# A change to a kernel

A Trainium2 kernel in raw Bass. Each change is traced through the code before it is run; then its result is given, and at the end why.

## The inputs

From the reference program:

~~~python
kernel_name = 'mk_seq_preln_d2_jaxref_r8_e9e58f'
~~~

The reference program's inputs, by name, type and shape:

~~~text
L0_attn_x: float32 [16, 256, 128]
L0_attn_Wq: float32 [128, 128]
L0_attn_bq: float32 [128]
L0_attn_Wk: float32 [128, 128]
L0_attn_bk: float32 [128]
L0_attn_Wv: float32 [128, 128]
L0_attn_bv: float32 [128]
L0_attn_Wg: float32 [128, 128]
L0_attn_bg: float32 [128]
L0_attn_Wo: float32 [128, 128]
L0_attn_bo: float32 [128]
L0_attn_gamma: float32 [128]
L0_attn_beta: float32 [128]
L0_ffn_gate_w: float32 [128, 64]
L0_ffn_gate_b: float32 [64]
L0_ffn_w1: float32 [64, 128, 512]
L0_ffn_b1: float32 [64, 512]
L0_ffn_w2: float32 [64, 512, 128]
L0_ffn_b2: float32 [64, 128]
L1_attn_W_kv_down: float32 [128, 128]
L1_attn_W_k_up: float32 [128, 128]
L1_attn_W_v_up: float32 [128, 128]
L1_attn_W_q: float32 [128, 128]
L1_attn_W_q_rope: float32 [128, 32]
L1_attn_W_k_rope: float32 [128, 32]
L1_attn_W_o: float32 [128, 128]
L1_ffn_Wr: float32 [8, 128]
L1_ffn_W1: float32 [8, 512, 128]
L1_ffn_W2: float32 [8, 128, 256]
~~~

## The kernel

This version passes the check below. Parts that the changes do not touch are left out, as marked.

~~~python
from contextlib import ExitStack
import numpy as np
import concourse.bass as bass
from concourse import mybir
ALU = mybir.AluOpType
ACT = mybir.ActivationFunctionType
AX = mybir.AxisListType
F32 = mybir.dt.float32
BF16 = mybir.dt.bfloat16
U32 = mybir.dt.uint32
U8 = mybir.dt.uint8
F16 = mybir.dt.float16
# ... lines 13 to 16 left out
GT = 4
GN = GT * P
NG = NT // GT
GB = GN // T
LEVELS = [1, 2, 4, 8, 16, 32, 64]
NL = len(LEVELS)
EPS = 1e-5
NLP = NL + 1
NM = NL - 1
HB = P // 2
# ... lines 27 to 70 left out
    def end(self, last=None):
        last = self.n if last is None else last
        assert self.k == last, (self.k, last)
def after(g, n):
    return not isinstance(g, int) or g >= n
# ... lines 76 to 81 left out
def steps(eng, stages, ahead=0, leave=0):
    lags = 1 + max(k for _, k in stages)
    def step(j, p, there):
        for stage, k in stages:
            if there(k):
                stage(Group(j, p, k))
    full = lags // 2 + ahead
    for s in range(2 * full):
        step(s // 2, s % 2, lambda k: 0 <= s - k)
    with eng.Fori(full, NG // 2) as j:
        for p in range(2):
            step(j, p, lambda k: True)
    for s in range(NG, NG + lags - 1 - leave):
        step(s // 2, s % 2, lambda k: s - k < NG)
# ... lines 96 to 101 left out
def build(nc, x, first_w, first_b, w1, b1t, w2, b2, second_w, W1t, W2t, out, const, masks, rope):
    with ExitStack() as ctx:
# ... lines 104 to 113 left out
        bank = [pairbank[i // 2][:, i % 2 * 512:(i % 2 + 1) * 512] for i in range(4)]
# ... lines 115 to 122 left out
        mask_sb = sb("mask_sb", [P, NM, GT * HB // 2], U8)
# ... lines 124 to 145 left out
        diag_m = sb("diag_m", [P, HB])
# ... lines 147 to 162 left out
        AS = eb("AS", [P, GT * HB])
        xnT = eb("xnT", [P, GN])
        Q = eb("Q", [P, 2, GN])
        K = eb("K", [P, 2, GN])
# ... lines 167 to 273 left out
        s_qe, s_ge, s_ve_ = sem("s_qe"), sem("s_ge"), sem("s_vev")
        s_lev, s_upd, s_aev = sem("s_lev"), sem("s_upd"), sem("s_aev")
# ... lines 276 to 331 left out
        def _(sp):
# ... lines 333 to 402 left out
            steps(sp, slots_of, 1)
# ... lines 404 to 439 left out
        def _(pool):
# ... lines 441 to 444 left out
            def scale_shift(i, grp):
                g = grp.g
                mine = slice(None), bass.ds(g * GT, GT)
                scale, shift = (rs0[mine], nb0[mine]) if i == 0 else (rs[:, i, :], nb[:, i, :])
# ... lines 449 to 457 left out
            def products(grp):
                g, p = grp.g, grp.par
                pool.wait_ge(s_ge, g + 1)
                if after(g, 2):
                    pool.wait_ge(s_upd, (g - 1) * NLP)
                link = Chain(pool, c_G, g, NL - 1)
# ... lines 464 to 483 left out
            steps(pool, [(lambda grp: scale_shift(0, grp), 0), (beta, 3), (lambda grp: scale_shift(1, grp), 3),
# ... lines 485 to 536 left out
            steps(pool, [(power4, NOW + 1), (gather0, 0), (power3, 1), (scatter1, NOW + 1)], 1, leave=1)
# ... lines 538 to 557 left out
        def _(act):
            act.wait_ge(s_const, 16 * NCONST)
            def norm_in(grp):
                act.wait_ge(s_xnTp, grp.g + 1)
                act.activation(xnT[:], bank[0][:], ACT.Copy).then_inc(s_xnT, 1)
            def queries_keys(grp):
                g, p = grp.g, grp.par
                act.wait_ge(s_q, g + 1)
                act.activation(Q[:, p], bank[1][:], ACT.Identity, bias=bq_c)
                act.wait_ge(s_k, g + 1)
                act.activation(K[:, p], bank[0][:], ACT.Identity, bias=bk_c).then_inc(s_qe, 1)
            def gate(grp):
                act.wait_ge(s_g, grp.g + 1)
                act.activation(G[:, grp.par], bank[1][:], ACT.Sigmoid, bias=bg_c).then_inc(s_ge, 1)
            def cross(grp):
                act.wait_ge(s_cross, grp.g + 1)
                act.activation(AXT[:], bank[4][:, 0:GB * P].rearrange("p (b n) -> p b n", b=GB), ACT.Copy).then_inc(s_axt, 1)
            def assembled(grp):
                g = grp.g
                act.wait_ge(s_ins, g + 1)
                if after(g, 2):
                    act.wait_ge(s_av, g - 1)
                act.activation(AD[:, grp.par], bank[2][:], ACT.Copy).then_inc(s_ad, 1)
            def attended(grp):
                act.wait_ge(s_av, grp.g + 1)
                act.activation(OT[:], bank[3][:], ACT.Copy).then_inc(s_ot, 1)
            def state_values(grp):
                g = grp.g
                act.wait_ge(s_v, g + 1)
                if after(g, 2):
                    act.wait_ge(s_av, g - 1)
                act.activation(V[:, grp.par].rearrange("p t d -> p (t d)"), bank[3][:], ACT.Copy).then_inc(s_ve_, 1)
            def router_in0(grp):
                act.wait_ge(s_xfTp, grp.g + 1)
                act.activation(xfT[:], router_bank(grp.g)[:], ACT.Copy).then_inc(s_xfT, 1)
            def logits0(grp):
                act.wait_ge(s_lg, grp.g + 1)
                act.activation(lg[:].rearrange("p t e -> p (t e)"), router_bank(grp.g)[:, 0:GT * E0], ACT.Copy).then_inc(s_lgc, 1)
            def tile_of(g, t):
                return X[:, bass.ds(g * GT + t, 1), :].rearrange("p o d -> p (o d)")
            def first_norm(grp, dst):
                g = grp.g
                stands_alone(act)
                for t in range(GT):
                    last = act.activation(dst[:, t, :], tile_of(g, t), ACT.Identity, bias=nb0[:, bass.ds(g * GT + t, 1)],
                                          scale=rs0[:, bass.ds(g * GT + t, 1)])
                return last
            def norm(grp):
                g, p = grp.g, grp.par
                act.wait_ge(s_rs[0], NRS * (g + 1))
                if after(g, 2):
                    act.wait_ge(s_xnTp, g - 1)
                first_norm(grp, xn[:, p]).then_inc(s_xn, 1)
            def norm_again(grp):
                if after(grp.g, 1):
                    act.wait_ge(s_wo, grp.g)
                first_norm(grp, xb).then_inc(s_xb, 1)
            def post_norm(grp):
                g = grp.g
                act.wait_ge(s_rs[1], NRS * (g + 1))
                for t in range(GT):
                    last = act.activation(Y[:, t, :], bank[4][:, t * P:(t + 1) * P], ACT.Identity, bias=nb[:, 1, t:t + 1], scale=rs[:, 1, t:t + 1])
                last.then_inc(s_yn, 1)
            def router_norm(grp):
                g, p = grp.g, grp.par
                act.wait_ge(s_rs[2], NRS * (g + 1))
                if after(g, 2):
                    act.wait_ge(s_xfst[p], 16 * grp.half)
                stands_alone(act)
                for t in range(GT):
                    last = act.activation(xf[:, p, t, :], tile_of(g, t), ACT.Identity, bias=nb[:, 2, t:t + 1], scale=rs[:, 2, t:t + 1])
                last.then_inc(s_xf, 1)
            def named(grp):
                g = grp.g
                act.wait_ge(s_oh, g + 1)
                if after(g, 1):
                    act.wait_ge(s_tbl, g)
                stands_alone(act)
                for t in range(GT):
# ... lines 637 to 644 stand in the diff
            gelus(0, 0)
            gelus(1, 1)
            with act.Fori(1, NPAIR // 2) as j:
                for p in range(2):
                    gelus(2 * j + p, p)
            act.wait_ge(s_gsub, 1)
            act.activation(gates[:], gates[:], ACT.Exp).then_inc(s_gexp, 1)
            act.wait_ge(s_foldp, 1)
            act.activation(wkvdT[:], bank[2][:, 0:P], ACT.Copy).then_inc(s_fold, 1)
            act.wait_ge(s_foldp, 2)
            act.activation(wf[:, 0:2 * P + 2 * DR], bank[3][:, 0:2 * P + 2 * DR], ACT.Copy).then_inc(s_fold, 1)
            def combined_norm(grp):
                act.wait_ge(s_rs[3], 2 * (grp.g + 1))
                if after(grp.g, 1):
                    act.wait_ge(s_xaTp, grp.g)
                stands_alone(act)
                for t in range(GT):
                    last = act.activation(xa[:, t, :], tile_of(grp.g, t), ACT.Identity, bias=nb[:, 3, t:t + 1], scale=rs[:, 3, t:t + 1])
                last.then_inc(s_xa, 1)
            def norm1_in(grp):
                act.wait_ge(s_xaTp, grp.g + 1)
                act.activation(xaT[:], bank[2][:], ACT.Copy).then_inc(s_xaT, 1)
            def rope_upper(grp):
                g = grp.g
                if after(g, 1):
                    for h in range(2):
                        for r in range(RD):
                            act.wait_ge(s_fill[h][r], fill_from[h] + FILLS * g - 16)
                act.wait_ge(s_rot, g + 1)
                act.activation(RR[0:2 * DR, 0], bank[3][0:2 * DR, :], ACT.Copy)
                for c in (1, 2):
                    last = act.activation(RR[c * DR:(c + 1) * DR, 1], bank[3][2 * DR:3 * DR, :], ACT.Copy)
                last.then_inc(s_rh, 1)
            def upper(grp, side):
                if after(grp.g, 1):
                    act.wait_ge(s_parts, 96 * grp.g)
                act.wait_ge((s_q1p, s_kp)[side], grp.g + 1)
                act.activation(qkh[:, side], bank[2][:], ACT.Copy).then_inc((s_qh, s_kh)[side], 1)
            def values_in(grp):
                act.wait_ge(s_v1p, grp.g + 1)
                act.activation(V1[:, grp.par, :, :, 0:HD], bank[2][:].rearrange("p (t h d) -> p t h d", t=GT, h=NH), ACT.Copy).then_inc(s_v1, 1)
            def shift_rows(grp, i):
                g, r = grp.g, i % RD
                act.wait_ge(s_mTp, g * ND + i + 1)
                if after(g, 1) or i >= 2:
                    act.wait_ge(s_shift[(i - 2) % RD], 32 * g + (16 * (1 + (i - 2) // RD) if i >= 2 else 0))
                act.activation(mT[:, i % 2, :], bank[7][0:16, 0:P], ACT.Copy).then_inc(s_mT, 1)
                act.wait_ge(s_mT, g * ND + i + 1)
                act.dma_start(SQ[KM:KS, 2 * r:2 * r + 2, :].bitcast(F32), mT[:, i % 2, :]).then_inc(s_shift[r], 16)
            def exponentials(grp, i, n):
                act.wait_ge(s_st, (grp.g * ND + i) * 4 + n + 1)
                act.activation(PT[:, i % 2, n, :], bank[4 + n % 2][:, P:512], ACT.Exp, scale=SCORE_SCALE).then_inc(s_exp, 1)
            def raw_out(grp, i):
                act.wait_ge(s_pv, grp.g * (ND // 2) + i // 2 + 1)
                act.activation(raw[:], bank[6][:], ACT.Copy).then_inc(s_raw, 1)
            def attended_in(grp):
                act.wait_ge(s_attTp, grp.g + 1)
                act.activation(attT[:], bank[3][:], ACT.Copy).then_inc(s_attT, 1)
            def router_in(grp):
                act.wait_ge(s_xgTp, grp.g + 1)
# ... lines 705 to 721 left out
            steps(act, slots_of, 1, leave=1)
# ... lines 723 to 766 left out
        def _(dve):
# ... lines 768 to 775 left out
            dve.wait_ge(s_cst, 16)
            dve.tensor_copy(iota_b[:], iota_e)
            dve.tensor_tensor(diag_m[:], ident[:, 0:HB], ident[:, HB:P], ALU.add)
            dve.tensor_copy(tri[:], cst[:, 128:256]).then_inc(s_tri, 1)
            dve.wait_ge(s_x, 16)
            def variance(i, link, src):
                sums(i, link, src)
                moments(i, link)
            def sums(i, link, src):
                stands_alone(dve)
                for t in range(GT):
                    last = dve.bn_stats(st[:, i, t, :], src[:, t, :])
                link(last)
            def moments(i, link):
                stands_alone(dve)
                for t in range(GT):
                    last = dve.bn_aggr(mv[:, i, t, :], st[:, i, t, :])
                if i < 3:
                    last.then_inc(s_ve[i], 1)
                    return
                link(last)
                if i < 4:
                    dve.tensor_scalar(nm[:, i, :], mv[:, i, :, 0], -1.0, None, ALU.mult)
                dve.tensor_scalar(ve[:, i, :], mv[:, i, :, 1], EPS, None, ALU.add).then_inc(s_ve[i], 1)
            def normalize(i, grp, src, dst):
                dve.wait_ge(s_rs[i], grp.g + 1)
                for t in range(GT):
                    last = dve.tensor_scalar(dst[:, t, :], src[:, t, :], mv[:, i, t, 0:1], rs[:, i, t:t + 1],
                                             ALU.subtract, ALU.mult)
                return last
            def layernorm(i, grp, link, src, dst):
                variance(i, link, src)
                return normalize(i, grp, src, dst)
            def bias_rows():
                dve.wait_ge(s_const, 16 * NCONST)
                link = Chain(dve, s_tri, 0, 9, first=2)
                link(dve.tensor_copy(b3h[:, 0], b3[:, 0]))
                link(dve.tensor_tensor(b3[:, 1], b3[:, 0], b3h[:, 0], ALU.subtract))
                link(dve.tensor_copy(b3h[:, 1], b3[:, 1]))
                link(dve.tensor_tensor(b3[:, 0], b3[:, 1], b3h[:, 1], ALU.subtract))
                dve.tensor_copy(b3h[:, 2], b3[:, 0])
                link(dve.tensor_scalar(b3h[:, 3], b3h[:, 0], ident[0:3, 0:1], None, ALU.mult))
                for j in (1, 2):
                    link(dve.scalar_tensor_tensor(b3h[:, 3], b3h[:, j], ident[0:3, j:j + 1], b3h[:, 3], ALU.mult, ALU.add))
                link.end()
            def norm_stats(grp):
                g = grp.g
                if after(g, 1):
                    dve.wait_ge(s_xmore, 16)
                    dve.wait_ge(s_rs[0], NRS * g)
                link = Chain(dve, c_F, g, 1)
                variance(0, link, X[:, bass.ds(g * GT, GT), :])
                link.end()
                if isinstance(g, int) and g == 0:
                    bias_rows()
            def diagonal(grp):
                g, p = grp.g, grp.par
                q, k, gg = Q[:, p], K[:, p], G[:, p]
                dve.wait_ge(s_ge, g + 1)
                dve.wait_ge(s_lev, g * NLP + 1)
# ... lines 836 to 842 stand in the diff
                q, k = Q[:, p], K[:, p]
                for lv in range(lo, hi):
                    m = LEVELS[lv - 1]
                    tcur = Tm[lv - 2][:, p] if lv > 1 else G[:, p]
                    dve.wait_ge(s_lev, g * NLP + lv + 1)
                    if lv > 1:
                        dve.wait_ge(c_G, g * (NL - 1) + lv - 1)
                    if m < 64:
                        t3 = tcur.rearrange("p (c two) -> p c two", two=2)
                        dve.tensor_tensor(blocks(q, m)[:, :, 1], blocks(q, m)[:, :, 1],
                                          t3[:, :, 0:1].broadcast_to([P, GN // m // 2, m]), ALU.mult)
                        dve.tensor_tensor(blocks(k, m)[:, :, 0], blocks(k, m)[:, :, 0],
                                          t3[:, :, 1:2].broadcast_to([P, GN // m // 2, m]), ALU.mult).then_inc(s_upd, 1)
                    else:
                        q4 = q.rearrange("p (b s two m) -> p b s two m", b=GB, s=2, two=2)
                        k4 = k.rearrange("p (b s two m) -> p b s two m", b=GB, s=2, two=2)
                        t4 = tcur.rearrange("p (b s two) -> p b s two", b=GB, s=2)
                        dve.tensor_tensor(q4[:, :, 1, 1], q4[:, :, 1, 1], t4[:, :, 1, 0:1].broadcast_to([P, GB, m]), ALU.mult)
                        dve.tensor_tensor(k4[:, :, 0, 0], k4[:, :, 0, 0], t4[:, :, 0, 1:2].broadcast_to([P, GB, m]), ALU.mult
                                          ).then_inc(s_upd, 1)
                    if m < 64:
                        dve.wait_ge(s_aev, g * NL + lv)
                        dve.copy_predicated(blocks(AS[:], m)[:, :, 1], mask_sb[:, lv - 1].rearrange("p (c m) -> p c m", m=m),
                                            blocks(bank[6 - lv % 2][:, 0:GT * HB], m)[:, :, 1]).then_inc(s_aev, 1)
            def post_a(grp):
                g, p = grp.g, grp.par
                link = Chain(dve, c_W, g, 4)
                dve.wait_ge(s_wo, g + 1)
                variance(1, link, bank[4][:].rearrange("p (t n) -> p t n", t=GT))
                link.end(1)
            def post_b(grp):
                g, p = grp.g, grp.par
                link = Chain(dve, c_W, g, 4, first=1)
                dve.wait_ge(s_yn, g + 1)
                link(dve.tensor_tensor(Y[:], Y[:], gamma_b.unsqueeze(1).broadcast_to([P, GT, P]), ALU.mult))
                dve.wait_ge(s_beta, g + 1)
                xt = X[:, bass.ds(g * GT, GT), :]
                link(dve.tensor_tensor(xt, xt, Y[:], ALU.add))
                link.end(3)
            def post_stats(grp):
                link = Chain(dve, c_W, grp.g, 4, first=3)
                variance(2, link, X[:, bass.ds(grp.g * GT, GT), :])
                link.end(4)
            def choose(grp):
                g = grp.g
                link = Chain(dve, c_H, g, 7)
                dve.wait_ge(s_lgc, g + 1)
                stands_alone(dve)
                best = top0[:, bass.ds(g * GT, GT), :]
                for t in range(GT):
                    last = dve.max(best[:, t, :], lg[:, t, :])
                link(last)
                for t in range(GT):
                    last = dve.max_index(ix[:, t, :], best[:, t, :], lg[:, t, :])
                link(last)
                link.end(2)
            def count_chosen(grp):
                g = grp.g
                link = Chain(dve, c_H, g, 7, first=2)
                mine = ix0[:, bass.ds(g * GT, GT), :]
                link(dve.tensor_copy(mine, ix[:, :, 0:K0]))
                link(dve.tensor_tensor(oh[:].rearrange("p t k e -> p (t k) e"), iota_b[:].unsqueeze(1).broadcast_to([P, GT * K0, E0]),
                                       mine.rearrange("p t k -> p (t k)").unsqueeze(2).broadcast_to([P, GT * K0, E0]), ALU.is_equal))
                dve.sem_inc(s_oh, 1)
                link(dve.tensor_tensor(M2[:], oh[:, :, 0], oh[:, :, 1], ALU.add))
                if after(g, 1):
                    dve.wait_ge(s_count, 3 * g)
                dve.tensor_tensor(M0[:], M2[:], oh[:, :, 2], ALU.add).then_inc(s_M, 1)
                link.end(5)
            def place(grp):
                g = grp.g
                link = Chain(dve, c_H, g, 7, first=5)
                pos = pos0[:, bass.ds(g * GT, GT), :]
                dve.wait_ge(s_pos, g + 1)
                link(dve.tensor_tensor(ohp[:], oh[:], router_bank(g)[:, 256:256 + GT * E0].rearrange("p (t e) -> p t e", t=GT).unsqueeze(2)
                                       .broadcast_to([P, GT, K0, E0]), ALU.mult))
                link(dve.tensor_reduce(pos, ohp[:], AX.X, ALU.add))
                dve.tensor_tensor(oa[:].rearrange("p t k e -> p (t k) e"), iota_b[:].unsqueeze(1).broadcast_to([P, GT * K0, CAP]),
                                  pos.rearrange("p t k -> p (t k)").unsqueeze(2).broadcast_to([P, GT * K0, CAP]), ALU.is_equal
                                  ).then_inc(s_oa, 1)
                link.end()
            def slots():
                dve.tensor_scalar(first_slot[:], ix0[:], float(CAP), None, ALU.mult).then_inc(s_oa, 1)
                dve.tensor_scalar(valid[:], pos0[:], float(CAP), None, ALU.is_lt)
                dve.wait_ge(s_oa, NG + 1)
                dve.scalar_tensor_tensor(gslot[:], pos0[:], float(CAP - 1), first_slot[:], ALU.min, ALU.add)
            def tabulate(grp):
                g = grp.g
                dve.wait_ge(s_tbl, g + 1)
                if after(g, 1):
                    dve.wait_ge(s_tadd, g)
# ... lines 934 to 941 stand in the diff
                dve.wait_ge(s_xsTp, pair + 1)
                dve.tensor_copy(xsT[:, i % 2], bank[7 * (i % 2)][:, 0:P]).then_inc(s_xsT, 1)
            def hidden(pair, i):
                dve.wait_ge(s_h, pair + 1)
                dve.tensor_copy(hs[:, i % 2], bank[1 + i % 2][:]).then_inc(s_hs, 1)
            def turn(pair, i):
                p = i % 2
                dve.wait_ge(s_hTp, pair + 1)
                dve.tensor_tensor(hT[:, p].rearrange("p c (e s) -> p c e s", e=2),
                                  bank[3 + p][:].rearrange("p (c e s) -> p c e s", c=HC, e=2),
                                  b1T[:, bass.ds(2 * pair, 2), :].rearrange("p e c -> p c e").unsqueeze(3).broadcast_to([P, HC, 2, CAP]),
                                  ALU.add).then_inc(s_hT, 1)
            def outputs(pair, i, lap):
                q = i % NQ
                dve.wait_ge(s_yp, pair + 1)
                if not (isinstance(lap, int) and lap == 0):
                    dve.wait_ge(s_yo[q], 16 * lap)
                dve.tensor_tensor(ys[:, q], bank[5 + i % 2][:, 0:P],
                                  b2_b[:, bass.ds(pair, 1)].rearrange("p o d -> p (o d)"), ALU.add).then_inc(s_ys, 1)
            def pairs(lap, left=NPAIR):
                for i in range(NQ):
                    pair = lap * NQ + i
                    turn(pair, i)
                    if i + AHEAD < left:
                        hidden(pair + AHEAD, i + AHEAD)
                    if i + AHEAD + 1 < left:
                        tokens_in(pair + AHEAD + 1, i + AHEAD + 1)
                    outputs(pair, i, lap)
            dve.wait_ge(s_b1, 48)
            tokens_in(0, 0)
            tokens_in(1, 1)
            hidden(0, 0)
            tokens_in(2, 2)
            hidden(1, 1)
            pairs(0)
            slots()
            with dve.Fori(1, NPAIR // NQ - 1) as lap:
                pairs(lap)
            pairs(NPAIR // NQ - 1, left=NQ)
            link = Chain(dve, c_T, 0, 8)
            for q in range(NQ):
                dve.wait_ge(s_yo[q], 16 * (NPAIR // NQ))
            dve.memset(onerow[:], 1.0)
            dve.memset(ones8[:], 1.0)
            dve.tensor_copy(identb[:], ident)
            for h in range(2):
                dve.tensor_scalar(maskq[:, h], cst[:, 128:256], MASKED, None, ALU.mult)
            dve.memset(M1[:, :, 0:1], 0.0)
            dve.memset(within1[:, :, 0:1], 0.0)
            dve.memset(within1[:, :, 1:GT + 1], 1.0)
            dve.memset(V1[:], 0.0)
            link(dve.tensor_tensor(Y[:, 0], cst[:, 128:256], ident, ALU.add))
            for h in range(2):
                last = dve.tensor_scalar(maskk[:, h], Y[:, 0], -MASKED, MASKED, ALU.mult, ALU.add)
            link(last)
            link(dve.memset(V1[:, :, :, :, HD:HD + 1], 1.0))
            dve.sem_inc(s_pre, 1)
            link(dve.tensor_tensor(gates[:], top0[:, :, 0:K0], top0[:, :, 0:1].broadcast_to([P, NT, K0]), ALU.subtract))
            dve.sem_inc(s_gsub, 1)
            dve.wait_ge(s_gexp, 1)
# ... lines 1002 to 1020 left out
            def combine(grp, lo, hi):
# ... lines 1022 to 1028 left out
                for k in range(lo, hi):
                    for t in range(GT):
                        xt = X[:, bass.ds(g * GT + t, 1), :].rearrange("p o d -> p (o d)")
                        gate = gates[:, bass.ds(g * GT + t, 1), k:k + 1].rearrange("p o k -> p (o k)")
                        last = dve.scalar_tensor_tensor(xt, R[:, p, t * K0 + k, :], gate, xt, ALU.mult, ALU.add)
# ... lines 1034 to 1163 left out
            def list_tiles(n, t0):
                mine = slice(t0, t0 + n)
# ... lines 1166 to 1168 left out
                dve.tensor_reduce(tl[:, 0, mine], cmp2[:, 0:n], AX.X, ALU.add)
                tiles(dve.tensor_reduce(tl[:, 1, mine], cmp3[:, 0:n], AX.X, ALU.add))
                tiles(dve.scalar_tensor_tensor(tl[:, 1, mine], iota_t[:, 0:n], float(P), tl[:, 1, mine], ALU.mult, ALU.add))
            def name_tiles(n, t0):
                mine = slice(t0, t0 + n)
                tiles(dve.tensor_scalar(tl[:, 0, mine], tl[:, 0, mine], float(E1 - 1), None, ALU.min))
                dve.tensor_copy(tli[:, 0, mine], tl[:, 0, mine])
                tiles(dve.tensor_scalar(tli[:, 1, mine], tl[:, 1, mine], float(E1 * REG - P), None, ALU.min))
# ... lines 1177 to 1207 left out
            steps(dve, slots_of, 1, leave=1)
# ... lines 1209 to 1233 left out
                dve.wait_ge(s_xs[q % NQ1], 16 * (lap * (LAP1 // NQ1) + q // NQ1 + 1))
                if q >= LAP1 or not isinstance(lap, int) or lap:
                    dve.wait_ge(s_yd, t - LAP1 + NQ1 + 1)
                dve.scalar_tensor_tensor(dest[:, q % LAP1:q % LAP1 + 1], xd[:, q % NQ1, P + 1:PX], tl[:, 0, bass.ds(t, 1)],
                                         xd[:, q % NQ1, P:P + 1], ALU.not_equal, ALU.add).then_inc(s_dest, 1)
            def lap_of(lap, left=ND1):
                for q in range(LAP1):
                    t = lap * LAP1 + q
                    d_turn(t, q % 2)
                    if q + AHEAD < left:
                        d_act(t + AHEAD, q % 2)
                    if q + AHEAD + 1 < left:
                        d_dest(t + AHEAD + 1, q + AHEAD + 1, lap)
                    if isinstance(t, int) and t in among:
                        among[t](last)
            among = {1: output_sums, 2: output_moments, 5: output_norm, 8: choose1, 9: count1, 10: place1, 11: tiles_left, 12: places_left,
                     13: late_list, 14: late_names}
            divide(last, ND // 2 - 1)
            for t in range(AHEAD + 1):
                d_dest(t, t, 0)
            d_act(0, 0)
            d_act(1, 1)
            for lap in range(AMONG // LAP1):
                lap_of(lap)
            with dve.Fori(AMONG // LAP1, ND1 // LAP1 - 1) as lap:
                lap_of(lap)
            lap_of(ND1 // LAP1 - 1, left=LAP1)
            dve.wait_ge(s_gexp, 2)
            tiles(dve.tensor_tensor(gsum[:], gt1[:, :, 0], gt1[:, :, 1], ALU.add))
            tiles(dve.reciprocal(gsum[:], gsum[:]))
            tiles(dve.tensor_tensor(gw1[:], gt1[:], gsum[:].unsqueeze(2).broadcast_to([P, NT, K1]), ALU.mult))
            dve.sem_inc(s_tiles, 1)
            tiles.end()
            for g in range(NG):
                dve.wait_ge(s_choice[g], choice_from + 16)
                for t in range(GT):
                    last = dve.scalar_tensor_tensor(X[:, g * GT + t, :], choice[g][:, t * K1, :], gw1[:, g * GT + t, 0:1],
                                                    X[:, g * GT + t, :], ALU.mult, ALU.add)
                last.then_inc(s_fin1, 1)
                dve.wait_ge(s_fin1, ended + g + 1)
                dve.wait_ge(s_scaled, ended + g + 1)
                xt = X[:, g * GT:(g + 1) * GT, :]
                dve.tensor_tensor(xt, xt, scaled[g], ALU.add).then_inc(s_fin, 1)
        @block.tensor
        def _(pe):
            pe.wait_ge(s_cst, 16)
            pe.wait_ge(s_const, 16 * NCONST)
            pe.wait_ge(s_tri, 9)
            def bias(out, row, n, cols):
                pe.matmul(out.rearrange("p (t n) -> p t n", t=n), ones[0:3, :], row.unsqueeze(1).broadcast_to([3, n, cols]),
                          start=True, stop=False, skip_group_check=True)
            def norm_in(grp):
                g, p = grp.g, grp.par
                pe.wait_ge(s_xn, g + 1)
                if after(g, 1):
                    pe.wait_ge(s_qe, g)
                for t in range(GT):
                    last = pe.transpose(bank[0][:, t * P:(t + 1) * P], xn[:, p, t, :], ident)
                last.then_inc(s_xnTp, 1)
            def queries_keys(grp):
# ... lines 1294 to 1300 stand in the diff
                if after(grp.g, 1):
                    pe.wait_ge(s_ve_, grp.g)
                if after(grp.g, 2):
                    pe.wait_ge(s_ot, grp.g - 1)
                bias(bank[3][:], bv_r, GT, P)
                for t in range(GT):
                    last = pe.matmul(bank[3][:, t * P:(t + 1) * P], xnT[:, t * P:(t + 1) * P], wv_sb[:], start=False, stop=True,
                                     skip_group_check=True)
                last.then_inc(s_v, 1)
            def gate(grp):
                pe.wait_ge(s_qe, grp.g + 1)
                pe.matmul(bank[1][:], wg_sb[:], xnT[:], start=True, stop=True).then_inc(s_g, 1)
            def level(grp, lo, hi):
                g, p = grp.g, grp.par
# ... lines 1315 to 1322 stand in the diff
                        pe.wait_ge(s_aev, g * NL + lv - 1)
                    if lv == NL:
                        if after(g, 1):
                            pe.wait_ge(s_ad, g)
                        for t in range(GT):
                            last = pe.matmul(bank[2][0:HB, t * P + HB:(t + 1) * P], K[:, p, t * P:t * P + HB], Q[:, p, t * P + HB:(t + 1) * P],
                                             start=True, stop=True)
                    else:
# ... lines 1331 to 1337 stand in the diff
                pe.wait_ge(s_aev, (g + 1) * NL)
                for h in range(2):
                    last = pe.matmul(bank[2][h * HB:(h + 1) * HB, :].rearrange("p (t n) -> p t n", t=GT)[:, :, h * HB:(h + 1) * HB],
                                     ident[:, h * HB:(h + 1) * HB], AS[:].rearrange("p (t n) -> p t n", t=GT), start=True, stop=True)
                last.then_inc(s_ins, 1)
            def cross(grp):
                g, p = grp.g, grp.par
                pe.wait_ge(s_upd, (g + 1) * NLP)
                if after(g, 1):
                    pe.wait_ge(s_yn, g)
                for b in range(GB):
                    last = pe.matmul(bank[4][:, b * P:(b + 1) * P], K[:, p, 2 * b * P:(2 * b + 1) * P],
                                     Q[:, p, (2 * b + 1) * P:(2 * b + 2) * P], start=True, stop=True)
                last.then_inc(s_cross, 1)
            def attended(grp):
                g, p = grp.g, grp.par
                pe.wait_ge(s_ve_, g + 2 if within(g, NG - 1) else NG)
                pe.wait_ge(s_axt, g + 1)
                pe.wait_ge(s_ad, g + 1)
                for b in range(GB):
                    v0, v1 = V[:, p, 2 * b], V[:, p, 2 * b + 1]
                    o0, o1 = (bank[3][:, (2 * b + s) * P:(2 * b + s + 1) * P] for s in range(2))
                    pe.matmul(o0, v0, AD[:, p, 2 * b * P:(2 * b + 1) * P], start=True, stop=True)
# ... lines 1361 to 1370 stand in the diff
                                     skip_group_check=True)
                last.then_inc(s_wo, 1)
            def router_in0(grp):
                g, p = grp.g, grp.par
                pe.wait_ge(s_xf, g + 1)
                if after(g, 1) and router_bank(g) is bank[7]:
                    pe.wait_ge(s_tadd, g)
                elif after(g, 1):
                    pe.wait_ge(s_ge, g + 1)
                for t in range(GT):
                    last = pe.transpose(router_bank(g)[:, t * P:(t + 1) * P], xf[:, p, t, :], ident)
                last.then_inc(s_xfTp, 1)
            def logits0(grp):
                pe.wait_ge(s_xfT, grp.g + 1)
                bias(router_bank(grp.g)[:, 0:GT * E0], gb_r, GT, E0)
                for t in range(GT):
                    last = pe.matmul(router_bank(grp.g)[:, t * E0:(t + 1) * E0], xfT[:, t * P:(t + 1) * P], gw_sb[:], start=False, stop=True,
                                     skip_group_check=True)
                last.then_inc(s_lg, 1)
            def earlier0(grp):
                g = grp.g
                pe.wait_ge(s_M, g + 1)
                if after(g, 1):
                    pe.wait_ge(s_count, 3 * g)
                dst = router_bank(g)[:, 256:256 + GT * E0]
                pe.matmul(dst, tri[:], M0[:].rearrange("p t e -> p (t e)"), start=True, stop=False, skip_group_check=True)
                for t in range(GT - 1):
                    pe.matmul(dst.rearrange("p (t e) -> p t e", t=GT)[:, t + 1:], ones[:], M0[:, t:t + 1, :].broadcast_to([P, GT - 1 - t, E0]),
                              start=False, stop=False, skip_group_check=True)
                pe.matmul(dst.rearrange("p (t e) -> p t e", t=GT), ones[:], count0[:].unsqueeze(1).broadcast_to([P, GT, E0]),
                          start=False, stop=True, skip_group_check=True).then_inc(s_pos, 1)
            def tabulate(grp):
                g = grp.g
                pe.wait_ge(s_oa, g + 1)
                pe.wait_ge(s_name, g + 1)
                pe.wait_ge(s_lgc, g + 1)
                for t in range(GT):
                    for k in range(K0):
                        for h in range(2):
                            last = pe.matmul(router_bank(g)[h * CAP:(h + 1) * CAP, 0:NPAIR], oa[:, t, k], ohid[:, t, k, h::2],
                                             start=(t == 0 and k == 0), stop=(t == GT - 1 and k == K0 - 1), skip_group_check=True)
# ... lines 1412 to 1420 stand in the diff
            logits0(last)
            earlier0(last)
            tabulate(last)
            def tokens_in(pair, i, lap):
                p, q = i % 2, i % NQ
                pe.wait_ge(s_tok[q], 16 * (lap * (PAIRS // NQ) + i // NQ + 1))
                pe.transpose(bank[7 * p][:, 0:P], xs[:, q, :], ident).then_inc(s_xsTp, 1)
            def hidden(pair, i, lap):
                p = i % 2
                pe.wait_ge(s_w[i], 32 * (lap + 1))
                pe.wait_ge(s_xsT, pair + 1)
                for h in range(2):
                    last = pe.matmul(bank[1 + p][h * CAP:(h + 1) * CAP, :], xsT[:, p, h * CAP:(h + 1) * CAP],
                                     w1r[:, 2 * i + h, :], start=True, stop=True)
                last.then_inc(s_h, 1)
            def turn(pair, i):
                p = i % 2
                pe.wait_ge(s_hs, pair + 1)
                for c in range(HC):
                    last = pe.transpose(bank[3 + p][:, c * P:(c + 1) * P], hs[:, p, c * P:(c + 1) * P], ident)
                last.then_inc(s_hTp, 1)
            def outputs(pair, i, first=False):
                p = i % 2
                pe.wait_ge(s_gT, pair + 1)
                if not first:
                    pe.wait_ge(s_ys, pair - 1)
                for c in range(HC):
                    for h in range(2):
                        last = pe.matmul(bank[5 + p][h * CAP:(h + 1) * CAP, 0:P], gT[:, p, c, h * CAP:(h + 1) * CAP],
                                         w2r[:, 2 * i + h, c, :], start=(c == 0), stop=(c == HC - 1), skip_group_check=True)
                last.then_inc(s_yp, 1)
            def ahead(lap, i, n):
                return (i + n) % PAIRS, lap + (i + n) // PAIRS
            def pairs(lap, last_lap=False, first_lap=False):
                for i in range(PAIRS):
                    pair = lap * PAIRS + i
                    turn(pair, i)
                    if not (last_lap and i + AHEAD >= PAIRS):
                        hidden(pair + AHEAD, *ahead(lap, i, AHEAD))
                    if not (last_lap and i + AHEAD + 1 >= PAIRS):
                        tokens_in(pair + AHEAD + 1, *ahead(lap, i, AHEAD + 1))
                    outputs(pair, i, first_lap and i < 2)
            tokens_in(0, 0, 0)
            tokens_in(1, 1, 0)
            hidden(0, 0, 0)
            tokens_in(2, 2, 0)
            hidden(1, 1, 0)
            pairs(0, first_lap=True)
            with pe.Fori(1, NROUND - 1) as lap:
                pairs(lap)
            pairs(NROUND - 1, last_lap=True)
            pe.wait_ge(s_w2c, 64)
            pe.wait_ge(s_pre, 1)
            pe.transpose(bank[2][:, 0:P], wkvd_sb, ident).then_inc(s_foldp, 1)
            pe.wait_ge(s_fold, 1)
            pe.matmul(bank[3][:, 0:2 * P + 2 * DR], wkvdT[:], wup_sb, start=True, stop=True).then_inc(s_foldp, 1)
            pe.wait_ge(s_fold, 2)
            pe.wait_ge(s_pre, 2)
            def norm1_in(grp):
                g = grp.g
# ... lines 1481 to 1626 left out
            steps(pe, slots_of, 1, leave=1)
# ... lines 1628 to 1683 left out
def constants():
# ... lines 1685 to 1692 left out
    masks = np.zeros((P, NM, GT, HB // 2), np.uint8)
    for level, m in enumerate(LEVELS[:NM]):
        j = np.arange(P)[:, None] % HB
        i = np.array([i for i in range(HB) if i // m % 2 == 1])[None]
        masks[:, level] = ((j // m % 2 == 0) & (i // m == j // m + 1))[:, None]
# ... lines 1698 to 1732 left out
~~~

## The check

Each version is built for the chip and then run in the instruction-level simulator with its race detector on. The run must end, and the outputs must be finite and agree with the reference within bounds. A version can fail by a data race, a semaphore race, a deadlock, NaN or inf, wrong values, a read of memory that it has not written, or a refusal by the build. The simulator fills memory that was never written with NaN and refuses most reads of bytes that still belong to an earlier tile. The race detector takes semaphore waits and drains, with what follows from them, as order. Queue order serves between TensorE's matmuls and transposes, except in the row-tile case below; on another engine it does not order a compute instruction's write after an earlier compute instruction's read, whatever the distance. It also counts as data races, when nothing orders them, two engines on one PSUM bank and 32-partition quadrant, reads included; two matmuls from different row tiles of one tiling mode into one bank and quadrant; and two Pool instructions in which different Q7 cores both read or both write the same 16 partitions, the cores being counted from each operand's start partition. A wait on an engine's compute instruction covers its earlier compute instructions. Most reads of SBUF or PSUM bytes last written under another tensor's name are refused, padding included.

## Change 1, to the kernel above

~~~diff
--- before.py
+++ after.py
@@ -637,8 +637,8 @@
                     last = act.activation(ohid[:, t].rearrange("p k e -> p (k e)"), oh[:, t].rearrange("p k e -> p (k e)"), ACT.Copy,
                                           scale=ids[:, bass.ds(g * GT + t, 1)])
                 last.then_inc(s_name, 1)
-            steps(act, [(attended, 3), (router_in0, 4), (logits0, 4), (norm_in, 1), (queries_keys, 1), (post_norm, 3), (state_values, 1),
-                        (gate, 1), (norm_again, 2), (norm, 0), (named, 4), (assembled, 2), (cross, 2), (router_norm, 3)])
+            steps(act, [(attended, 3), (router_in0, 4), (norm, 0), (logits0, 4), (norm_in, 1), (post_norm, 3), (queries_keys, 1),
+                        (state_values, 1), (named, 4), (gate, 1), (assembled, 2), (cross, 2), (norm_again, 2), (router_norm, 3)])
             def gelus(pair, par):
                 act.wait_ge(s_hT, pair + 1)
                 act.activation(gT[:, par], hT[:, par], ACT.Gelu).then_inc(s_gT, 1)
@@ -836,7 +836,7 @@
                 dve.tensor_tensor(q, q, gg, ALU.mult).then_inc(s_upd, 1)
                 if after(g, 1):
                     dve.wait_ge(s_ins, g)
-                dve.tensor_tensor(AS[:].rearrange("p (t n) -> p t n", t=GT), bank[6][:, 0:GT * HB].rearrange("p (t n) -> p t n", t=GT),
+                dve.tensor_tensor(AS[:].rearrange("p (t n) -> p t n", t=GT), bank[1][:, 0:GT * HB].rearrange("p (t n) -> p t n", t=GT),
                                   diag_m[:].unsqueeze(1).broadcast_to([P, GT, HB]), ALU.mult).then_inc(s_aev, 1)
             def level(grp, lo, hi):
                 g, p = grp.g, grp.par
@@ -934,8 +934,8 @@
                 dve.tensor_tensor(table[:], table[:], router_bank(g)[:, 0:NPAIR], ALU.add).then_inc(s_tadd, 1)
             def lev(n):
                 return lambda grp: level(grp, n, n + 1), 2
-            steps(dve, [(diagonal, 2), (norm_stats, 0), lev(1), (tabulate, 5), (post_a, 3), lev(2), (choose, 4), lev(3), (count_chosen, 4), lev(4),
-                        (post_b, 3), lev(5), (post_stats, 3), lev(6), lev(7), (place, 4)])
+            steps(dve, [lev(1), (norm_stats, 0), lev(2), (tabulate, 5), lev(3), (post_a, 3), lev(4), (choose, 4), lev(5), (count_chosen, 4),
+                        lev(6), (post_b, 3), lev(7), (post_stats, 3), (place, 4), (diagonal, 1)])
             dve.wait_ge(s_tadd, NG)
             dve.tensor_scalar(sid[:], table[:], float(NTOK // 2), None, ALU.add).then_inc(s_sid, 1)
             def tokens_in(pair, i):
@@ -1294,7 +1294,7 @@
                 g = grp.g
                 pe.wait_ge(s_xnT, g + 1)
                 if after(g, 1):
-                    pe.wait_ge(s_ge, g)
+                    pe.wait_ge(s_aev, (g - 1) * NL + 1)
                 pe.matmul(bank[1][:], wq_sb[:], xnT[:], start=True, stop=True).then_inc(s_q, 1)
                 pe.matmul(bank[0][:], wk_sb[:], xnT[:], start=True, stop=True).then_inc(s_k, 1)
             def state_values(grp):
@@ -1315,8 +1315,6 @@
                 for lv in range(lo, hi):
                     if lv == 0:
                         pe.wait_ge(s_ge, g + 1)
-                        if after(g, 1):
-                            pe.wait_ge(s_aev, g * NL)
                     else:
                         pe.wait_ge(s_upd, g * NLP + lv)
                     if 2 <= lv < NL:
@@ -1331,7 +1329,8 @@
                         for t in range(GT):
                             for h in range(2):
                                 mine = slice(t * P + h * HB, t * P + (h + 1) * HB)
-                                last = pe.matmul(bank[6 - lv % 2][h * HB:(h + 1) * HB, t * HB:(t + 1) * HB], K[:, p, mine], Q[:, p, mine], start=True, stop=True)
+                                last = pe.matmul(bank[6 - lv % 2 if lv else 1][h * HB:(h + 1) * HB, t * HB:(t + 1) * HB], K[:, p, mine], Q[:, p, mine],
+                                                 start=True, stop=True)
                     last.then_inc(s_lev, 1)
             def insert(grp):
                 g = grp.g
@@ -1361,10 +1360,11 @@
                     pe.matmul(o1, v0, AXT[:, b], start=True, stop=False)
                     last = pe.matmul(o1, v1, AD[:, p, (2 * b + 1) * P:(2 * b + 2) * P], start=False, stop=True)
                 last.then_inc(s_av, 1)
-            def output(grp):
+            def output_base(grp):
                 bias(bank[4][:], bo_r, GT, P)
                 pe.wait_ge(s_xb, grp.g + 1)
                 pe.matmul(bank[4][:], ident, xb[:].rearrange("p t d -> p (t d)"), start=False, stop=False, skip_group_check=True)
+            def output(grp):
                 pe.wait_ge(s_ot, grp.g + 1)
                 for t in range(GT):
                     last = pe.matmul(bank[4][:, t * P:(t + 1) * P], OT[:, t * P:(t + 1) * P], wo_sb[:], start=False, stop=True,
@@ -1412,9 +1412,9 @@
                 last.then_inc(s_tbl, 1)
             def lev(lo, hi):
                 return lambda grp: level(grp, lo, hi), 2
-            steps(pe, [lev(1, 2), (attended, 3), (tabulate, 5), (router_in0, 4), (output, 3), lev(2, 3), (logits0, 4), (norm_in, 1), lev(3, 4),
-                       (queries_keys, 1), lev(4, 5), (earlier0, 4), (state_values, 1), lev(5, 6), (gate, 1), lev(6, 7),
-                       lev(7, 8), (insert, 2), (lambda grp: level(grp, 0, 1), 1), (cross, 2)], leave=2)
+            steps(pe, [lev(1, 2), (tabulate, 5), (router_in0, 4), lev(2, 3), (output_base, 3), lev(3, 4), (output, 3), (logits0, 4),
+                       lev(4, 5), (norm_in, 1), lev(5, 6), (queries_keys, 1), lev(6, 7), (state_values, 1), (earlier0, 4), (gate, 1),
+                       lev(7, 8), (insert, 2), (lambda grp: level(grp, 0, 1), 1), (cross, 2), (attended, 2)], leave=2)
             last_but_one, last = Group(NG // 2 - 1, 0, 0), Group(NG // 2 - 1, 1, 0)
             router_in0(last)
             tabulate(last_but_one)
~~~

### Trace

1. The diff in order.
 - ACT `steps`: same stages and lags, new order. `norm` comes third, `post_norm` precedes `queries_keys`, and `norm_again` moves near the end.
 - DVE `diagonal`: reads `bank[1]` instead of `bank[6]`.
 - DVE `steps`: `diagonal` goes from lag 2 first to lag 1 last. The order opens `lev(1), norm_stats, lev(2), tabulate, lev(3), post_a`.
 - PE `queries_keys`: the wait before writing `bank[1]` changes from `s_ge >= g` to `s_aev >= (g - 1) * NL + 1`.
 - PE `level`, lv 0: the wait `s_aev >= g * NL` is removed, and the output goes to `bank[1]`.
 - PE `output` is split. `output_base` holds the bias and xb matmuls into `bank[4]`.
 - PE `steps`: new order, with `attended` moved from lag 3 to lag 2, last.

2. Constants: NL = 7, NLP = 8. On PE and DVE the largest lag is 5, so lags = 6 and full = 3. Steps s = 0..5 are therefore issued straight-line before the `Fori`. A stage of lag k works on group s - k.

3. Bank 1. Is each owner finished before the next write?
 - Q is written, and ACT evicts it on the way to `s_qe`. `gate` waits `s_qe >= g + 1`.
 - Level 0 waits `s_ge >= g + 1`, and `diagonal` waits `s_lev >= g*8 + 1`, then reads with an increment of `s_aev`.
 - For g = 3, `queries_keys` waits `s_aev >= 2*7 + 1 = 15`. Groups 0 and 1 give 14, and `diagonal(2)` gives the 15th.
 The chain is closed by the new `s_aev` wait.

4. Banks 5 and 6 without the removed wait.
 - L1(g) writes bank 5 after `s_upd >= 8g + 1`. That increment comes from `diagonal(g)`, which DVE issues after lev 7 of g - 1, so the earlier copies are covered.
 - L2(g) writes bank 6 after `s_aev >= 7g + 1`, later than lev 6 of g - 1.
 No race here. The `s_upd` counts also stay in sequence: 8 for group 0, then 9 from `diagonal(1)`.

5. Bank 4. `output_base` issues its bias matmul before waiting on `s_xb`. Can it overwrite the cross product before ACT copies it? `attended(g)` ran at the end of the previous PE step and waits `s_axt >= g + 1`. Closed.

6. Bank 3, AXT and OT with `attended` at lag 2.
 - At step s, `state_values(s-1)` waits `s_ot >= s - 2`, which covers `attended(s-3)`.
 - `attended(s-2)` then waits `s_ve_ >= s` in the ordinary case, so `bank[3]` has been evicted.
 - ACT writes AXT for g after `s_cross >= g + 1`, and PE issued `attended(g-1)` before that.
 - OT(g) is written after `s_av >= g + 1`, and `output(g-1)` is earlier on PE.
 These hold.

7. Progress between PE and DVE at the top of a step. PE order is L1(s-2), `tabulate(s-5)`, `router_in0(s-4)`, L2(s-2). DVE order is lev 1(s-2), `norm_stats(s)`, lev 2(s-2), `tabulate(s-5)`. Does `router_in0` need something DVE now does after lev 2? The line is `if after(g, 1) and router_bank(g) is bank[7]: pe.wait_ge(s_tadd, g)`.

8. Which bank is it? The definition of `router_bank` is left out. In the epilogue `router_in0(last)` is issued before `tabulate(last_but_one)`, which points to a special bank for the last group only. The other branch waits only `s_ge >= g + 1`. For an ordinary group at lag 4, that would not protect a bank that later groups use. Banks 0 to 6 are all taken by the loop, so ordinary groups use `bank[7]`, and the `s_tadd` branch applies to them.

9. Steps 0 to 4.
 - `router_in0` first runs at s = 4 with g = 0, and `after(0, 1)` is false, so there is no `s_tadd` wait.
 - DVE `tabulate` has lag 5 and has not run, so `s_tadd` = 0.
 - Through s = 4, lev 2 on DVE waits for L2 on PE, and PE reaches it.

10. Step s = 5, PE. L1(3) waits `s_upd >= 25`, supplied by `diagonal(3)` at the end of DVE step 4. `tabulate(0)` can run, since its `s_oa`, `s_name` and `s_lgc` producers belong to step 4. It increments `s_tbl` to 1. `router_in0(1)` then waits `s_tadd >= 1`. L2(3) stands behind it on the same queue.

11. Step s = 5, DVE. lev 1(3) waits `s_lev >= 3*8 + 2 = 26`, which L1(3) gives. `norm_stats(5)` follows. lev 2(3) waits `s_lev >= 3*8 + 3 = 27`. That increment comes only from L2(3), because `last.then_inc(s_lev, 1)` fires once per level and level 0(3) and L1(3) give 25 and 26. `tabulate(0)`, the stage that raises `s_tadd` to 1, stands behind lev 2(3).

12. Could another increment release either wait? The only printed increment of `s_tadd` is in DVE's `tabulate`, and the `dve.wait_ge(s_tadd, NG)` after DVE's `steps` fits one per group with no extra. No other printed engine raises `s_lev`. In the old order DVE had `lev(1), tabulate, post_a, lev(2)`, so `tabulate(0)` needed only L1 and the PE `tabulate`, and the cycle was absent. The Trainium skill's PSUM page describes the Vector queue as strict FIFO, and its TensorE page keeps matmuls in program order with only weight loads pulled ahead. Neither queue can pass its blocked wait.

13. The circle is: PE `router_in0(1)` waits for DVE `tabulate(0)`. That stands behind DVE lev 2(3), which waits for PE L2(3), queued behind `router_in0(1)`. ACT and Pool supply neither semaphore. The rest of the reordering, `norm` on ACT included, cannot break it.

14. Weighing. The bank and buffer changes in steps 3 to 6 close on printed waits. The cycle at s = 5 is met on every schedule, in the prologue, before any output is stored. Its one unseen support is that `router_bank(1)` is `bank[7]`, which the printed branches and epilogue indicate. The forecast is a hang.

Verdict before the run: it deadlocks (chance of passing: 4 in 100).

### Result

The version deadlocked.

~~~text
DeadlockException: Deadlock detected!
simulate(): machine quiescent with 14 timeline(s) still parked — deadlock:
  Core 0: PE waits for DVE, DVE waits for PE.
  The program has branches, so an instruction said to be still to come may never run.
  Core 0: PE is stuck at I-8701 (Matmult, kernel.py:1381): s_tadd (Sem144) is 0 and must be >= 1. DVE I-4987 (TensorTensor, kernel.py:934) would add 1, but comes 4 instructions after I-4981, where DVE is stuck; 7 more instructions would add to it.
  Core 0: DVE is stuck at I-4981 (EventSemaphore, just before kernel.py:852): s_lev (Sem126) is 26 and must be >= 27. PE I-8714 (Matmult, kernel.py:1332) would add 1, but comes 12 instructions after I-8701, where PE is stuck; 37 more instructions would add to it.
  Core 0: SP is stuck at I-92 (DMACopy, kernel.py:359): s_xf (Sem135) is 2 and must be >= 3. ACT I-2793 (Activation, kernel.py:628) adds 1 on each pass of its loop, and ACT is stuck in that loop at I-2797; 4 more instructions would add to it.
  Core 0: ACT is stuck at I-2797 (
~~~

## Trying a fix

Steps 10, 11 and 13 found it: PE `router_in0(1)` lacks `s_tadd` 1, DVE `lev(2)` lacks `s_lev` 27, and each supplier queues behind the other wait. `tabulate` must precede `lev(2)` on DVE; moving it leaves PE's new order whole. The ACT report is cut.

~~~diff
--- before.py
+++ after.py
@@ -935,5 +935,5 @@
             def lev(n):
                 return lambda grp: level(grp, n, n + 1), 2
-            steps(dve, [lev(1), (norm_stats, 0), lev(2), (tabulate, 5), lev(3), (post_a, 3), lev(4), (choose, 4), lev(5), (count_chosen, 4),
+            steps(dve, [lev(1), (norm_stats, 0), (tabulate, 5), lev(2), lev(3), (post_a, 3), lev(4), (choose, 4), lev(5), (count_chosen, 4),
                         lev(6), (post_b, 3), lev(7), (post_stats, 3), (place, 4), (diagonal, 1)])
             dve.wait_ge(s_tadd, NG)
~~~

DVE `tabulate(0)` now needs only PE `tabulate(0)`, which stands before `router_in0(1)`; its inputs come from the step before. `s_tadd` then releases `router_in0`, and L2 follows. Counts and space stay the same. The later printed waits, such as `choose` after `lev(4)` and `named` after `count_chosen`, find their suppliers earlier in both queues. The remaining risk is the left-out Pool order from step 5 on, and races that the hang hid. Chance of passing: 85 in 100.

The patched version passed the check.

The run confirms the patch: `tabulate` ahead of `lev(2)` on DVE ends the deadlock, and no race or wrong value that it hid appeared; it was not run on a chip. It cures the fault and gives up one piece of the change, `lev(2)` ahead of `tabulate` on DVE. Moving PE `router_in0` behind L2 would also open the circle, but no run tested that. The Pool order stayed a left-out part.

## Why change 1 failed

The deciding rule, from the code and the message, is that no queue passes a blocked wait, so a stage that raises a semaphore may not stand behind a wait fed from behind the instruction that needs it. Before the change `tabulate` stood ahead of `lev(2)` on DVE, which protected these lines. By the skill pages that step 12 names, a chip would hang too (not run).

The trace in hindsight. Steps 7 and 9 to 13 decided it, together with the conclusion of step 8 for group 1; these hold.

Step 8 rested on the left-out `router_bank`. The message settles that the `s_tadd` wait is issued for group 1, hence that this group uses `bank[7]`. It does not show that the special bank belongs to the last group only.

The closures in steps 3 to 6 were not tested in full by the failing run, which stopped too early. The patched version keeps those lines and met no race in the check.

To carry over. When stages of in-order engines are reordered, list the queues for each step that runs a different set of stages or guarded waits, here s = 5 among them, and check that no stage raising a semaphore now stands behind a wait fed from behind the instruction that needs that semaphore.
